# A change to a kernel

A Trainium2 kernel in Tile. Each change is traced through the code before it is run; then its result is given, and at the end why.

## The inputs

From the reference program:

~~~python
kernel_name = 'mk_decoder_postln_d2_seqx_r8_a44d4e'
~~~

The reference program's inputs, by name, type and shape:

~~~text
x: float32 [32, 128, 128]
ctx_1024: float32 [32, 128, 128]
mask_BxS2_bk0: bool [32, 128]
mask_Bx1xSxS2_ik1: int32 [32, 1, 128, 128]
L0_attn_Wk: float32 [128, 128]
L0_attn_Wv: float32 [128, 128]
L0_attn_Wr: float32 [128, 128]
L0_attn_Wo: float32 [128, 128]
L0_attn_spatial_decay: float32 [128]
L0_attn_spatial_first: float32 [128]
L0_attn_mix_k: float32 [128]
L0_attn_mix_v: float32 [128]
L0_attn_mix_r: float32 [128]
L0_xattn_sa_wq: float32 [128, 1024]
L0_xattn_sa_wk: float32 [128, 1024]
L0_xattn_sa_wv: float32 [128, 1024]
L0_xattn_sa_wo: float32 [1024, 128]
L0_xattn_sa_bo: float32 [128]
L0_xattn_ca_wq: float32 [128, 1024]
L0_xattn_ca_wk: float32 [128, 1024]
L0_xattn_ca_wv: float32 [128, 1024]
L0_xattn_ca_wo: float32 [1024, 128]
L0_xattn_ca_bo: float32 [128]
L0_xattn_ln1_g: float32 [128]
L0_xattn_ln1_b: float32 [128]
L0_xattn_ln2_g: float32 [128]
L0_xattn_ln2_b: float32 [128]
L0_xattn_ln3_g: float32 [128]
L0_xattn_ln3_b: float32 [128]
L0_xattn_fc1_w: float32 [128, 512]
L0_xattn_fc1_b: float32 [512]
L0_xattn_fc2_w: float32 [512, 128]
L0_xattn_fc2_b: float32 [128]
L0_ffn_norm_weight: float32 [128]
L0_ffn_gate_w: float32 [8, 128]
L0_ffn_w1: float32 [8, 256, 128]
L0_ffn_b1: float32 [8, 256]
L0_ffn_w2: float32 [8, 128, 256]
L0_ffn_b2: float32 [8, 128]
L1_attn_Wq: float32 [128, 128]
L1_attn_bq: float32 [128]
L1_attn_Wk: float32 [128, 128]
L1_attn_bk: float32 [128]
L1_attn_Wv: float32 [128, 128]
L1_attn_bv: float32 [128]
L1_attn_Wo: float32 [128, 128]
L1_attn_bo: float32 [128]
L1_xattn_Wq: float32 [128, 128]
L1_xattn_bq: float32 [128]
L1_xattn_Wk: float32 [128, 128]
L1_xattn_bk: float32 [128]
L1_xattn_Wv: float32 [128, 128]
L1_xattn_bv: float32 [128]
L1_xattn_Wo: float32 [128, 128]
L1_ffn_gate_w: float32 [8, 128]
L1_ffn_w1: float32 [8, 128, 448]
L1_ffn_w2: float32 [8, 448, 128]
L1_ffn_w3: float32 [8, 128, 448]
~~~

## The kernel

This version passes the check below. Parts that the changes do not touch are left out, as marked.

~~~python
from contextlib import ExitStack
import numpy as np
import concourse.bass as bass
import concourse.tile as tile
from concourse import mybir
from concourse.masks import make_identity
F32 = mybir.dt.float32
FR = mybir.dt.float32r
BF = mybir.dt.bfloat16
U8 = mybir.dt.uint8
I32 = mybir.dt.int32
AF = mybir.ActivationFunctionType
ALU = mybir.AluOpType
AX = mybir.AxisListType
PSUM = bass.MemoryType.PSUM
NEG = -3.4028234663852886e38
G = 4
GT = G * 128
SHIFT = {1: 0, 2: 0, 3: 4, 4: 0, 5: -24, 6: 8, 7: 0}
CUTS = 2
CAP = 40
W8 = 7
V9 = 5
WV = 24
VT = 15 * 9 + WV
BUFS = dict(big=5, v=8, qk=3, e=6, pt=4, xs=4, cs=5, xb=2, msk=2, res=2, x=4)
TAG = dict(y="x", rres="res", wstage="xs", sx="xs", sc="cs", mask0="msk", v="v", qk="qk", e="e", p="pt",
           o="big", wo="big", sot="x", sxb="xb", sres="res", ctx="res", fx="xs", fxb="v", fh="big", fres="res", x1="x", fres2="res", lt="res",
           mt="res", acc="xb", ct8="msk", mh="v", mres="res", parts="qk", stack="big", ob="v", ax="cs", at="pt", ar="pt",
           ap="e", ok="pt", ares="cs", oT="v", xwo="pt", mi="xb", m="msk", cx="xs", cc="v", xt="pt", xr="v", xp="e",
           xres="cs", pre="big", turn="xs", turnw="v", kT="xs", kh="x", kl="cs", hot="xs", d="big", w="e", hh="e", hl="qk",
           w2="pt", eo="big", kres="v", mx0="xs", mx1="cs", s0="msk", s1="xb", x="x")
# ... lines 33 to 39 stand in the diff
L6 = dict(pre=0, rope=2, v=3, part=5, spill=12, take=16, smax=19, mrow=19, mread=4, probs=29, values=30,
          norm=32, oproj=34, done=38)
L7 = dict(pre=1, one=2, v=3, part=4, spill=9, mask=13, take=13, probs=14, values=16, oproj=18, ln=22, done=24)
# ... lines 43 to 49 stand in the diff
    def __init__(self, get):
        self.get = get
    def __getitem__(self, k):
        return self.get()[k]
class Net:
    def __init__(self, ctx, tc, a, ngroups):
        self.ctx, self.tc, self.nc, self.a, self.ng = ctx, tc, tc.nc, a, ngroups
        nc = self.nc
        self.cst = ctx.enter_context(tc.tile_pool(name="cst", bufs=1))
        self.wp = ctx.enter_context(tc.tile_pool(name="wp", bufs=1))
        self.ps = ctx.enter_context(tc.tile_pool(name="ps", bufs=1, space=PSUM))
        self.sm = ctx.enter_context(tc.tile_pool(name="sm", bufs=3))
        self.dp = ctx.enter_context(tc.tile_pool(name="dp", bufs=1, space=bass.MemoryType.DRAM))
        self.hand = {}
        self.toturn, self.topv = [], []
        self.last = self.seen = self.pvz = self.dst = self.spare2 = None
        self.wk = ctx.enter_context(tc.tile_pool(name="wk", bufs=1))
        self.ident = self.cst.tile([128, 128], F32, name="ident")
        make_identity(nc, self.ident)
        self.identb = self.cst.tile([128, 128], BF, name="identb")
        nc.gpsimd.tensor_copy(self.identb, self.ident)
        self.mhalf = self.cst.tile([128, G], F32, name="mhalf")
        nc.gpsimd.memset(self.mhalf, -0.5)
        self.rev = self.cst.tile([128, 8], F32, name="rev")
        nc.gpsimd.iota(self.rev, [[-1, 8]], base=8, channel_multiplier=0,
                       allow_small_or_imprecise_dtypes=True)
    def pst(self, use):
        tag = BANK[use]
        return self.ps.tile([128, 512], F32, name=tag, tag=tag, bufs=BANKS[tag])
    def t(self, use, shape=None, dt=F32, p=128):
        tag = TAG[use]
        return self.wk.tile([p] + (shape or [GT]), dt, name=tag, tag=tag, bufs=BUFS[tag])
    def tok(self, tag):
        return self.t(tag, [G, 128])
    def row(self, key, n=128, pool=None):
        t = (pool or self.cst).tile([128, n], F32, name="row_" + key)
        self.nc.sync.dma_start(out=t, in_=self.a[key].partition_broadcast(128))
        return t
    def col(self, key, n=1, pool=None):
        t = (pool or self.cst).tile([128, n], F32, name="col_" + key)
        self.nc.sync.dma_start(out=t, in_=self.a[key])
        return t
    def w8(self, dt=F32):
        return self.wp.tile([128, 2064], dt, name="w8", tag="w8", bufs=W8)
    def load(self, dst, key, lo=0):
        n = dst.shape[-1]
        self.nc.sync.dma_start(out=dst, in_=self.a[key][:, lo:lo + n])
        return dst
    def halves(self, st, hi, lo):
        self.nc.scalar.copy(hi, st)
        self.nc.gpsimd.tensor_tensor(lo, st, hi.bitcast(F32), ALU.subtract)
    def split_slab(self, key, lo=0, n=1024, t=None):
        if t is None:
            t = self.w8(FR)
        hi, lw = t[:, 0:n], t[:, n:2 * n]
        for c in range(0, n, 512):
            m = min(512, n - c)
            st = self.wp.tile([128, 512], F32, name="wst", tag="wst", bufs=1)[:, :m]
            self.nc.sync.dma_start(out=st, in_=self.a[key][:, lo + c:lo + c + m])
            self.halves(st, hi[:, c:c + m], lw[:, c:c + m])
        return hi, lw
    def split(self, src, tag):
        nc = self.nc
        hi, lo = self.t(tag, dt=FR), self.t(tag, dt=FR)
        nc.scalar.copy(hi, src)
        nc.vector.tensor_tensor(lo, src, hi.bitcast(F32), ALU.subtract)
        return hi, lo
    def mm3(self, out, wh, wl, xh, xl):
        mm = self.nc.tensor.matmul
        mm(out=out, lhsT=wh, rhs=xh, start=True, stop=False)
        mm(out=out, lhsT=wh, rhs=xl, start=False, stop=False)
        mm(out=out, lhsT=wl, rhs=xh, start=False, stop=True)
    def block(self, calls, *waits):
        tc = self.tc
        def mm(out, lhsT, rhs, more):
            if more is None:
                return self.nc.tensor.transpose(out, lhsT, rhs)
            return self.nc.tensor.matmul(out=out, lhsT=lhsT, rhs=rhs, **more)
        dep = lambda i, of, kind: tc.add_manual_dep(
            i, of.name, mybir.DependencyInfo(kind, mybir.DependencyReason.DATA), reason="block")
        for n, (out, w, x, more) in enumerate(calls):
            if n == 0:
                i = mm(out, w, x, more)
                for z in waits:
                    dep(i.ins, z.ins, mybir.DependencyClass.Sync)
            else:
                with tc.high_priority():
                    i = mm(out, w, x, more)
            if self.last is not None:
                dep(i.ins, self.last.ins, mybir.DependencyClass.NoSync)
            self.last = i
    def joint(self, first=(), *waits, hold=True):
        turn = self.toturn.pop(0) if self.toturn and len(self.toturn) >= (3 if hold else 1) else None
        val = self.topv.pop(0) if self.topv and len(self.topv) >= (1 if hold else 1) else None
# ... lines 144 to 181 left out
    def ln(self, r, eps, gb=None, act=False, pool=False):
        nc = self.nc
        R = range(r.shape[1])
        st = self.sm.tile([128, G, 6], F32, name="bst")
# ... lines 186 to 195 left out
        def apply(x=None):
            if x is None:
                x = self.tok("y")
            if pool:
                for b in R:
                    nc.gpsimd.tensor_scalar(x[:, b, :], r[:, b, :], mv[:, b, 0:1], rs[:, b:b + 1], ALU.subtract, ALU.mult)
                for v, op in zip(gb or (), (ALU.mult, ALU.add)):
                    nc.gpsimd.tensor_tensor(x, x, v.unsqueeze(1).to_broadcast([128, len(R), 128]), op)
                return x
            for b in R:
                if act:
                    nc.scalar.activation(x[:, b, :], r[:, b, :], AF.Identity, bias=nm[:, b:b + 1], scale=rs[:, b:b + 1])
# ... lines 208 to 223 left out
    def rwkv_setup(self):
# ... lines 225 to 236 left out
        nc.scalar.activation(ew, v[:, 3:4], AF.Exp, scale=1.0 / 128)
# ... lines 238 to 240 left out
    def rwkv_parts(self, g, done, cuts=1):
        nc, a = self.nc, self.a
        st = {}
# ... lines 244 to 270 left out
        def proj(c):
# ... lines 272 to 276 left out
            for i in range(3):
# ... lines 278 to 283 left out
                elif i == 1:
                    nc.scalar.copy(st["v"][:, c], p)
                else:
                    nc.scalar.activation(st["er"][:, c], p, AF.Exp, scale=-1.0)
# ... lines 288 to 322 left out
    def xattn_w(self, n, i):
# ... lines 324 to 336 left out
        t = self.t("wo", [2, 1024], FR)
        w["wo"] = t[:, 0], t[:, 1]
        for c in range(0, 1024, 512):
            x = self.load(self.t("wstage"), f"{n}_wo", c)
            self.halves(x, *(t[:, c:c + 512] for t in w["wo"]))
        w["bo"] = self.row(f"{n}_bo")
        return w
    def xattn_units(self, g, getw, kv, done):
        nc = self.nc
        w = Later(getw)
        st = {}
        def load():
            st["x"] = self.hand.pop(g) if g in self.hand else self.getx(g)
# ... lines 350 to 353 left out
        def pre():
            st["xh"], st["xl"] = self.split(self.xT_ps(st.pop("x")), "sx")
            st["kh"], st["kl"] = self.split(st.pop("c"), "sc") if kv else (st["xh"], st["xl"])
            msk = self.t("mask0")
            nc.gpsimd.tensor_scalar(msk, st.pop("mu"), NEG, 0.0, ALU.mult, ALU.add)
            st["msk"] = msk
            st["v"] = {}
        def vproj(half, b):
# ... lines 362 to 366 left out
            (nc.scalar.copy if b % 2 else nc.vector.tensor_copy)(v, vp)
            st["v"][half, b] = v
        def proj(p):
# ... lines 370 to 374 left out
            nc.scalar.copy(qt, qp)
# ... lines 376 to 379 left out
        def scores(p):
            qt, kt = st.pop(("q", p))
# ... lines 382 to 384 left out
            for b in range(G):
                t = slice(b * 128, (b + 1) * 128)
                for h in range(2):
                    r = slice(h * 64, h * 64 + 64)
                    first.append((s[h][:, t], qt[r, t], kt[r, t], dict(start=True, stop=True)))
            self.joint(first, self.seen)
            es = []
            for h in range(2):
# ... lines 393 to 402 left out
                for b in range(G):
                    t = slice(b * 128, (b + 1) * 128)
                    nc.scalar.activation(e[:, t], e[:, t], AF.Exp, bias=nm[:, b:b + 1], scale=0.125,
# ... lines 406 to 408 left out
                i = nc.gpsimd.tensor_tensor(e3, e3, ri.unsqueeze(2).to_broadcast([128, G, 128]), ALU.mult)
# ... lines 410 to 414 left out
            def copies():
                ts = [self.t("p") for _ in range(2)]
                for h in range(2):
                    for z in range(2):
                        d = ts[h].rearrange("p (b z i) -> p b z i", z=2, i=64)[:, :, z, :]
                        s_ = pts[z][:, h * 256:h * 256 + 256].rearrange("p (b i) -> p b i", i=64)
                        last = (nc.vector.tensor_copy if h else nc.scalar.copy)(d, s_)
                self.topv.append((last, lambda: pv(p, lambda h, b: ts[h][:, b * 128:b * 128 + 128]), lambda: keep(p)))
            self.toturn.append((i, turns, copies))
        def pv(p, pt):
            o = st["o", p] = self.pst("pv")
            calls = []
            for b in range(G):
                t = slice(b * 128, (b + 1) * 128)
                for h in range(2):
                    c = (p % 4) * 128 + h * 64
                    calls.append((o[h * 64:h * 64 + 64, t], st["v"][p // 4, b][:, c:c + 64], pt(h, b),
                                  dict(start=True, stop=True)))
            return calls
        def keep(p):
            o = st.pop(("o", p))
# ... lines 436 to 438 left out
            nc.scalar.copy(hi, o)
# ... lines 440 to 442 left out
        def bias():
            x = st.pop("x")
            st["xb"] = self.tok("sxb")
            nc.gpsimd.tensor_tensor(st["xb"], x, w["bo"].unsqueeze(1).to_broadcast([128, G, 128]), ALU.add)
        def oproj(p):
            out = self.pst("oproj")
            n = 0
            for q in range(p - PER + 1, p + 1):
                hi, lo = (st["ot", q // 2][:, q % 2, z, :] for z in range(2))
                wh, wl = (t[:, q * 128:(q + 1) * 128] for t in w["wo"])
                for a_, b_ in ((wh, hi), (wl, hi), (wh, lo)):
                    nc.tensor.matmul(out=out, lhsT=a_, rhs=b_, start=n == 0, stop=n == 3 * PER - 1)
                    n += 1
            if p < PER:
                st["of"] = self.t("sot")
                nc.scalar.copy(st["of"], out)
            else:
                nc.vector.tensor_tensor(st["of"], out, st["of"], ALU.add)
        def final():
            of = st.pop("of")
# ... lines 463 to 469 left out
        for p in range(8):
# ... lines 471 to 481 left out
            if p % PER == PER - 1:
# ... lines 483 to 499 left out
    def fc_parts(self, g, getw, done):
        nc = self.nc
        w = Later(getw)
        st = {}
        def load():
            st["x"] = self.getx(g)
        def pre():
# ... lines 507 to 509 left out
            nc.gpsimd.tensor_tensor(xb, x, w["b2"].unsqueeze(1).to_broadcast([128, G, 128]), ALU.add)
# ... lines 511 to 535 left out
    def top2(self, v):
        nc, sm = self.nc, self.sm
        n = v.shape[1]
        e8 = [128, n, 8]
        rev = self.rev.unsqueeze(1).to_broadcast(e8)
        oh, mx = [], []
        for i in range(2):
# ... lines 543 to 545 left out
            nc.vector.tensor_tensor(eq, v, m.unsqueeze(2).to_broadcast(e8), ALU.is_equal)
# ... lines 547 to 550 left out
            nc.vector.tensor_tensor(o, eq, c.unsqueeze(2).to_broadcast(e8), ALU.is_equal)
# ... lines 552 to 558 left out
    def logits(self, gw, xh, xl, lg):
# ... lines 560 to 563 left out
        nc.scalar.copy(lt, lp[0:8, :])
# ... lines 565 to 586 left out
    def moe_units(self, g, getw, done):
        nc, sm = self.nc, self.sm
        w = Later(getw)
        st = {}
        def load():
            st["x"] = self.getx(g)
        def pre():
            x = st.pop("x")
# ... lines 595 to 607 left out
            nc.scalar.activation(th, tp, AF.Copy, scale=w["nw"])
# ... lines 609 to 613 left out
        def route():
# ... lines 615 to 620 left out
            nc.scalar.activation(th, d, AF.Tanh, scale=0.5)
# ... lines 622 to 625 left out
            nc.vector.tensor_tensor(c, o1, p[:, 0, :].unsqueeze(2).to_broadcast([128, G, 8]), ALU.mult)
            nc.vector.tensor_tensor(o2, o2, p[:, 1, :].unsqueeze(2).to_broadcast([128, G, 8]), ALU.mult)
            nc.vector.tensor_tensor(c, c, o2, ALU.add)
            st["c"] = c
        def turn_c():
# ... lines 631 to 635 left out
            nc.scalar.copy(ct, tp[0:8, :])
# ... lines 637 to 642 left out
                f = slice(k % 8 * 128, k % 8 * 128 + 128)
                hp = self.pst("hid")
                self.mm3(hp, hi[:, f], lo[:, f], *st["t"])
                h = self.t("mh")
                nc.scalar.activation(h, hp, AF.Gelu, bias=w["b1"][:, k:k + 1])
                hs.append(h)
            st["h", e] = hs
        def outp(e):
            hs = st.pop(("h", e))
            o = self.pst("outp").rearrange("p (b d) -> p b d", d=128)
            acc, c = st["acc"], st["c"]
            for b in range(G):
                for i in range(2):
                    k = e * 2 + i
                    nc.tensor.matmul(out=o[:, b, :], lhsT=hs[i][:, b * 128:(b + 1) * 128],
                                     rhs=w["w2"][:, k * 128:k * 128 + 128], start=i == 0, stop=i == 1)
            for b in range(G):
                nc.vector.scalar_tensor_tensor(acc[:, b, :], o[:, b, :], c[:, b, e:e + 1], acc[:, b, :],
                                               ALU.mult, ALU.add)
        def post():
            o = self.pst("b2").rearrange("p (b d) -> p b d", d=128)
            for b in range(G):
                nc.tensor.matmul(out=o[:, b, :], lhsT=st["ct"][:, b * 128:(b + 1) * 128], rhs=w["b2"],
                                 start=True, stop=True)
            res = self.tok("mres")
            nc.vector.tensor_tensor(res, o, st["acc"], ALU.add)
            st["ln"] = self.ln(res, 1e-5)
        units = []
        for e in range(8):
            u = [(L5["hid"], lambda e=e: hid(e)), (L5["outp"], lambda e=e: outp(e))]
            if e == 0:
                u = [(L5["load"], load), (L5["pre"], pre), (L5["route"], route), (L5["turn"], turn_c)] + u
            if e == 7:
                u += [(L5["post"], post), (L5["done"], lambda: done(st["ln"]()))]
            units.append(u)
        return units
    def parts3(self, q, p, r, rev=False):
        nc = self.nc
        i, j, k = p[::-1] if rev else p
        nc.gpsimd.tensor_scalar(i, q, 1.0, 0.0, ALU.mult, ALU.add)
        nc.gpsimd.tensor_tensor(r, q, i, ALU.subtract)
        nc.gpsimd.tensor_scalar(j, r, 1.0, 0.0, ALU.mult, ALU.add)
        nc.gpsimd.tensor_tensor(k, r, j, ALU.subtract)
    def scratch(self, k):
        if self.dst is None:
            self.dst = []
            for i in range(3):
                d = self.dp.tile([64, 2, 8, 2, GT], BF, name=f"d_st{i}")
                self.nc.sync.dma_start(out=d[48:64], in_=self.a["pad_bf"])
                self.dst.append(d)
        return self.dst[k % 3]
    def parts(self):
        return self.t("parts", [3, 2, GT], BF)
    def spill(self, k, p):
        dma = self.nc.sync.dma_start
        d = self.scratch(k)
        rows = lambda lo, n: d[lo * 8:(lo + n) * 8].rearrange("(a d) r q z t -> (d r q) a z t", d=8)
        dma(out=rows(0, 3), in_=p)
        for z in range(2):
            dma(out=rows(3, 2)[:, :, z, :], in_=p[:, z:z + 2, z, :])
        dma(out=rows(5, 1)[:, 0], in_=p.rearrange("p a z t -> p (a z) t")[:, 0:6:5, :])
        return d
    def stack(self, d, h, n, slab=False):
        if slab:
            s = self.wp.tile([128, 4128], BF, name="w8", tag="w8", bufs=W8)
            s = s[:, 0:8 * GT].rearrange("p (q z t) -> p q z t", q=4, z=2)
        else:
            s = self.t("stack", [4, 2, GT], BF)
        for par in range(2):
            self.nc.sync.dma_start(out=s[par * 64:par * 64 + n], in_=d[0:n, par, h * 4:h * 4 + 4])
        return s
    def pad9(self):
        self.v9 = []
        t = self.w8()
        self.more9(t[:, 768:2064])
        return t[:, 0:768]
    def more9(self, t):
        for k in range(min(t.shape[1] // VT, V9 * G - len(self.v9))):
            c = t[:, k * VT:k * VT + VT]
            v = c[:, 0:144].rearrange("p (h c) -> p h c", c=9)
            self.nc.gpsimd.memset(v[:, :, 8:9], 1.0)
            self.nc.gpsimd.memset(c[:, 144:VT], 0.0)
            self.v9.append((v, c))
    def values9(self, j, v, ps, ob, last):
        nc = self.nc
        pq, at = j // 4, j % 2
        o = self.bank()
        calls = []
        for par in range(2):
            c = (at * 2 + par) * 128
            for k in range(4):
                h = 2 * (pq * 4 + k) + par
                calls.append((o[k * 32:k * 32 + WV, c:c + 128], v[:, h * 9:h * 9 + WV], ps[par][:, k * 128:(k + 1) * 128],
                              dict(start=True, stop=True, tile_position=(0, k * 32))))
        self.block(calls, last)
        ob = ob or self.t("ob")
        nc.scalar.copy(ob[:, pq * 256:pq * 256 + 256], o[:, at * 256:at * 256 + 256])
        return ob
    def bank(self):
        if self.pvz is None:
            self.pvz = self.pst("bank")
            self.nc.vector.memset(self.pvz, 0.0)
        return self.pvz
    def v9proj(self, g, b, kh, kl, wh, wl, bv):
        vp = self.pst("v9")
        t = slice(b * 128, (b + 1) * 128)
        self.mm3(vp[:, 0:128], kh[:, t], kl[:, t], wh, wl)
        k = (g + 1) % V9 * G + b
        if k >= len(self.v9):
            self.more9(self.w8())
        v, c = self.v9[k]
        h8 = lambda t: t.rearrange("p (h d) -> p h d", d=8)
        self.nc.vector.tensor_tensor(v[:, :, 0:8], h8(vp[:, 0:128]), h8(bv), ALU.add)
        return c
    def att_w(self):
        w = {}
        w["w"] = self.split_slab("a1_w", 0, 640)
        self.w9 = c = self.pad9()
        for i, k in enumerate(("wo", "cos", "sin", "bv", "bo")):
            w[k] = c[:, i * 128:(i + 1) * 128]
            src = self.a["a1_" + k]
            self.nc.sync.dma_start(out=w[k], in_=src.partition_broadcast(128) if k[0] == "b" else src)
        w["b"] = self.col("a1_b", 4)
        return w
    def att_units(self, g, getw, done):
        nc, sm = self.nc, self.sm
        w = Later(getw)
        st = {}
        b3 = lambda t: t.rearrange("p (b s) -> p b s", s=128)
        bc = lambda t: t.unsqueeze(1).to_broadcast([128, G, 128])
        def load():
            st["x"] = self.getx(g)
        def pre():
            st["xh"], st["xl"] = self.split(self.xT_ps(st.pop("x")), "ax")
        def rope(i, half):
            n = 2 * i + 1 - half
            f = slice(n * 128, n * 128 + 128)
            qp = self.pst("rope")
            self.mm3(qp, w["w"][0][:, f], w["w"][1][:, f], st["xh"], st["xl"])
            t = self.t("at")
            nc.vector.scalar_tensor_tensor(b3(t), b3(qp), w["b"][:, n:n + 1], bc(w["cos" if half else "sin"]),
                                           ALU.add, ALU.mult)
            if half:
                nc.gpsimd.tensor_tensor(t, t, st.pop(("t", i)), ALU.add)
            st["t", i] = t
        def part(i):
            if i == 0:
                st["p"] = self.parts()
            self.parts3(st.pop(("t", i)), [st["p"][:, a, i, :] for a in range(3)], self.t("ar"), i == 1)
        def spill():
            st["d"] = self.spill(g, st.pop("p"))
        def take(h):
            st["s", h] = self.stack(st["d"], h, 50, g > 1 and h == 0)
        def vproj(b):
            st["v", b] = self.v9proj(g, b, st["xh"], st["xl"], w["w"][0][:, 512:640], w["w"][1][:, 512:640], w["bv"])
        def cross(j, l):
            h, b = j // 4, j % 4
            t = slice(b * 128, b * 128 + 128)
            sk = st["s", h]
            s = [self.pst("cross1" if l else "cross0") for _ in range(2)]
            calls = []
            for k in range(4):
                for par in range(2):
                    p = slice(par * 64, par * 64 + 48 + 2 * l)
                    calls.append((s[par][:, k * 128:(k + 1) * 128], sk[p, k, l, t],
                                  sk[p, k, 1 - l, t], dict(start=True, stop=True)))
            self.block(calls)
            return s
        def smax(j):
            h, b = j // 4, j % 4
            s = cross(j, 0)
            if j == 0:
                st["mx"] = sm.tile([128, 2, 2, 4, G], F32, name="amx", bufs=3)
            for par in range(2):
                nc.vector.reduce_max(st["mx"][:, h, par, :, b],
                                     s[par].rearrange("p (k j) -> p k j", j=128), AX.X)
        def mrow(h):
            tp = self.pst("mrow")
            nc.tensor.transpose(tp[0:32, 0:128], st["mx"][:, h].rearrange("p a q b -> p (a q b)"), self.ident)
            p = sm.tile([32, 2, 128], BF, name="m2", bufs=2)
            nc.scalar.activation(p[:, 0, :], tp[0:32, 0:128], AF.Copy, scale=-1.0)
            nc.vector.scalar_tensor_tensor(p[:, 1, :], tp[0:32, 0:128], -1.0, p[:, 0, :], ALU.mult, ALU.subtract)
            st["m", h] = p
        def mwrite(h):
            d = self.dp.tile([2, 32, 128], BF, name="d_m", tag="d_m", bufs=4)
            nc.sync.dma_start(out=d.rearrange("a r i -> r a i"), in_=st.pop(("m", h)))
            st["m", h] = d
        def mread(h):
            d = st.pop(("m", h))
            for par in range(2):
                nc.sync.dma_start(out=st["s", h][par * 64 + 48:par * 64 + 50, :, 0, :],
                                  in_=d[:, par * 16:par * 16 + 16, :].rearrange("a (q b) i -> a q (b i)", b=G))
        def probs(j):
            s = cross(j, 1)
            st["p", j] = []
            for par in range(2):
                p = self.t("ap")
                st["last", j] = nc.scalar.activation(p, s[par], AF.Exp, scale=8 ** -0.5)
                st["p", j].append(p)
        def values(j):
            st["ob", j % 4] = self.values9(j, st["v", j % 4], st.pop(("p", j)), st.get(("ob", j % 4)),
                                           st.pop(("last", j)))
        def norm(b):
            ob = st.pop(("ob", b))
            tp = self.pst("norm")
            for s in range(4):
                nc.tensor.transpose(tp[:, s * 128:(s + 1) * 128], ob[:, s * 128:(s + 1) * 128], self.ident)
            tv = tp.rearrange("p (h c) -> p h c", c=32)
            r = sm.tile([128, 16], F32, name="ar")
            nc.vector.reciprocal(r, tv[:, :, 8])
            if b == 0:
                st["ok"] = self.t("ok", [G, 16, 8])
            nc.vector.tensor_tensor(st["ok"][:, b], tv[:, :, 0:8], r.unsqueeze(2).to_broadcast([128, 16, 8]), ALU.mult)
        def again():
            st["x"] = self.getx(g)
        def bias():
            st["res"] = self.tok("ares")
            nc.gpsimd.tensor_tensor(st["res"], st.pop("x"), bc(w["bo"]), ALU.add)
        def oproj():
            tp = self.pst("oT")
            for b in range(G):
                nc.tensor.transpose(tp[:, b * 128:(b + 1) * 128], st["ok"][:, b].rearrange("p h d -> p (h d)"),
                                    self.ident)
            oT = self.t("oT")
            nc.scalar.copy(oT, tp)
            o = self.pst("aout").rearrange("p (b d) -> p b d", d=128)
            for b in range(G):
                nc.tensor.matmul(out=o[:, b, :], lhsT=oT[:, b * 128:(b + 1) * 128], rhs=w["wo"],
                                 start=True, stop=True)
            res = st.pop("res")
            nc.vector.tensor_tensor(res, o, res, ALU.add)
            st["ln"] = self.ln(res, 1e-5, act=True)
        units = []
        for j in range(8):
            h = j // 4
            u = [(L6["smax"], lambda j=j: smax(j)), (L6["probs"], lambda j=j: probs(j), 2),
                 (L6["values"], lambda j=j: values(j), 1)]
            if j == 0:
                u += [(0, load), (L6["pre"], pre), (L6["spill"], spill)]
                u += [(L6["v"] + 2 * b, lambda b=b: vproj(b)) for b in range(G)]
                for i in range(2):
                    u += [(L6["rope"] + 4 * i, lambda i=i: rope(i, 0)), (L6["rope"] + 2 + 4 * i, lambda i=i: rope(i, 1)),
                          (L6["part"] + 4 * i, lambda i=i: part(i))]
            if j % 4 == 0:
                u.append((L6["take"], lambda h=h: take(h)))
            if j % 4 == 3:
                m = L6["mrow"]
                u += [(m, lambda h=h: mrow(h)), (m + 2, lambda h=h: mwrite(h)), (m + L6["mread"], lambda h=h: mread(h))]
            if h:
                u.append((L6["norm"], lambda b=j % 4: norm(b)))
            if j == 5:
                u += [(L6["norm"] - 2, again), (L6["norm"], bias)]
            if j == 7:
                o = L6["oproj"]
                u += [(o, oproj), (L6["done"], lambda: done(st["ln"](), nc.scalar))]
            units.append([p if len(p) > 2 else (*p, -p[0]) for p in u])
        return units
    def xat_w(self):
        w = {}
        if not hasattr(self, "wx"):
            self.wx = self.w8(FR)
        w["w"] = self.split_slab("x1_w", 0, 384, self.wx[:, 1024:1792])
        w["wo"] = self.load(self.t("xwo"), "x1_wo")
        self.nc.gpsimd.tensor_scalar(w["wo"], w["wo"], 0.5 * 8 ** -0.5, 0.0, ALU.mult, ALU.add)
        w["bv"] = (self.w9 if hasattr(self, "w9") else self.pad9())[:, 640:768]
        self.nc.sync.dma_start(out=w["bv"], in_=self.a["x1_bv"].partition_broadcast(128))
        w["b"] = self.col("x1_b", 2)
        return w
    def xat_units(self, g, getw, done):
        nc = self.nc
        w = Later(getw)
        st = {}
        b3 = lambda t: t.rearrange("p (b s) -> p b s", s=128)
        def load():
            st["x"] = self.getx(g)
            st["c"] = self.ctx_load(g)
        def mload():
            st["mi"] = self.t("mi", [G, 128], I32)
            nc.sync.dma_start(out=st["mi"], in_=self.a["mask1"][:, g * G:(g + 1) * G, :])
        def mask():
            st["m"] = self.t("m", [G, 128], BF)
            nc.vector.tensor_scalar(st["m"], st.pop("mi"), 0.0, -1e9, ALU.is_equal, ALU.mult)
        def pre():
            st["xh"], st["xl"] = self.split(self.xT_ps(st.pop("x")), "cx")
            st["kh"], st["kl"] = self.split(st.pop("c"), "cc")
        def one(i, xh, xl):
            f = slice(i * 128, i * 128 + 128)
            qp = self.pst("one")
            self.mm3(qp, w["w"][0][:, f], w["w"][1][:, f], xh, xl)
            t1 = self.t("xt")
            nc.scalar.activation(t1, qp, AF.Identity, bias=w["b"][:, i:i + 1])
            st["t", i] = t1
        def part(i):
            if i == 0:
                st["p"] = self.parts()
            self.parts3(st.pop(("t", i)), [st["p"][:, a, i, :] for a in range(3)], self.t("xr"), i == 1)
        def spill():
            st["d"] = self.spill(g + self.ng, st.pop("p"))
        def take(h):
            st["s", h] = self.stack(st["d"], h, 48)
        def vproj(b):
            st["v", b] = self.v9proj(g + self.ng, b, st["kh"], st["kl"], w["w"][0][:, 256:384], w["w"][1][:, 256:384],
                                     w["bv"])
        def probs(j):
            h, b = j // 4, j % 4
            t = slice(b * 128, b * 128 + 128)
            s = [self.pst("silu1" if j % 2 else "silu0") for _ in range(2)]
            for par in range(2):
                nc.tensor.matmul(out=s[par], lhsT=self.identb,
                                 rhs=st["m"][:, b, :].unsqueeze(1).to_broadcast([128, 4, 128]), start=True, stop=False)
            calls = []
            for k in range(4):
                for par in range(2):
                    r = slice(par * 64, par * 64 + 48)
                    calls.append((s[par][:, k * 128:(k + 1) * 128], st["s", h][r, k, 1, t], st["s", h][r, k, 0, t],
                                  dict(start=False, stop=k == 3)))
            self.block(calls)
            ps = []
            for par in range(2):
                p = self.t("xp")
                nc.scalar.activation(p, s[par], AF.Tanh, scale=0.5 * 8 ** -0.5)
                st["last", j] = nc.vector.scalar_tensor_tensor(p, p, 1.0, s[par], ALU.add, ALU.mult)
                ps.append(p)
            st["p", j] = ps
        def values(j):
            st["ob", j % 4] = self.values9(j, st["v", j % 4], st.pop(("p", j)), st.get(("ob", j % 4)),
                                           st.pop(("last", j)))
        def oproj(b):
            ob = st.pop(("ob", b))
            if b == 0:
                st["op"] = self.pst("xout").rearrange("p (b d) -> p b d", d=128)
            for s in range(4):
                nc.tensor.matmul(out=st["op"][:, b, :], lhsT=ob[:, s * 128:(s + 1) * 128],
                                 rhs=w["wo"][:, s * 128:(s + 1) * 128], start=s == 0, stop=s == 3)
            if b == G - 2:
                st["x"] = self.getx(g)
            if b == G - 1:
                res = self.tok("xres")
                nc.vector.tensor_tensor(res, st["op"], st["x"], ALU.add)
                st["ln"] = self.ln(res, 1e-5)
        units = []
        for j in range(8):
            u = [(L7["probs"], lambda j=j: probs(j), 2), (L7["values"], lambda j=j: values(j), 1)]
            if j == 0:
                u += [(0, load), (L7["pre"], pre), (L7["spill"], spill), (L7["mask"] - 2, mload), (L7["mask"], mask)]
                u += [(L7["v"] + b, lambda b=b: vproj(b)) for b in range(G)]
                for i in range(2):
                    u += [(L7["one"] + 2 * i, lambda i=i: one(i, *((st["kh"], st["kl"]) if i else (st["xh"], st["xl"])))),
                          (L7["part"] + 2 * i, lambda i=i: part(i))]
            if j % 4 == 0:
                u.append((L7["take"], lambda h=j // 4: take(h)))
            if j > 3:
                u.append((L7["oproj"], lambda b=j % 4: oproj(b)))
            if j == 7:
                u += [(L7["ln"], lambda: st.update(y=st["ln"]())), (L7["done"], lambda: done(st["y"]))]
            units.append([p if len(p) > 2 else (*p, -p[0]) for p in u])
        return units
    def cap_w(self):
        nc = self.nc
        w = {}
        w["g"] = self.gate_w("m1_gate")
        w["w2"] = self.dp.tile([4, 128, 2, 1024], F32, name="d_w2")
        w["d13"] = self.dp.tile([7, 128, 2, 1024], F32, name="d_w13")
        w["tri"] = self.cst.tile([128, 128], BF, name="tri")
        nc.sync.dma_start(out=w["tri"], in_=self.a["tri"])
        w["slot"] = self.cst.tile([128, 8, CAP], F32, name="slot")
        nc.gpsimd.iota(w["slot"], [[0, 8], [1, CAP]], base=1, channel_multiplier=0,
                       allow_small_or_imprecise_dtypes=True)
        w["w13"] = []
        return w
    def presplit(self, key, i, d):
        nc = self.nc
        t = self.t("pre", [2, 1024], FR)
        for c in range(0, 1024, 512):
            st = self.wp.tile([128, 512], F32, name="wst", tag="wst", bufs=1)
            nc.sync.dma_start(out=st, in_=self.a[key][:, i * 1024 + c:i * 1024 + c + 512])
            self.halves(st, t[:, 0, c:c + 512], t[:, 1, c:c + 512])
        nc.gpsimd.dma_start(out=d[i], in_=t.bitcast(F32))
    def cap_w13(self, w, i):
        t = self.w8(FR)[:, 0:2048].rearrange("p (z c) -> p z c", z=2)
        self.nc.sync.dma_start(out=t.bitcast(F32), in_=w["d13"][i])
        w["w13"].append((t[:, 0, :], t[:, 1, :]))
    def turn(self, c, use):
        nc = self.nc
        tp = self.pst(use)
        for k in range(3):
            n = min(3, 8 - 3 * k) * CAP
            nc.tensor.transpose(tp[0:n, k * 128:k * 128 + 128], c[:, k * 3 * CAP:k * 3 * CAP + n], self.ident)
        t = self.t(use, [384])
        nc.scalar.copy(t[0:3 * CAP, 0:256], tp[0:3 * CAP, 0:256])
        nc.vector.tensor_copy(t[0:2 * CAP, 256:384], tp[0:2 * CAP, 256:384])
        return t
    def cap_sg(self, sg, getw, done):
        nc, sm = self.nc, self.sm
        w = Later(getw)
        st = {}
        NB = 2 * G
        e8 = lambda t: t.unsqueeze(2).to_broadcast([128, NB, 8])
        def load(i):
            st["x", i] = self.getx(2 * sg + i)
        def pre(i):
            x = st.pop(("x", i))
            st["T", i] = self.split(self.xT_ps(x), "kT")
            xf = x.rearrange("p b d -> p (b d)")
            xh = self.t("kh", dt=FR)
            xl = self.t("kl", dt=FR)
            nc.scalar.copy(xh, xf)
            nc.gpsimd.tensor_tensor(xl, xf, xh.bitcast(F32), ALU.subtract)
            st["k", i] = xh, xl
        def logit(i):
            if i == 0:
                st["lg"] = sm.tile([128, NB, 8], F32, name="r_lg", bufs=1)
            self.logits(w["g"], *st.pop(("T", i)), st["lg"][:, i * G:(i + 1) * G, :])
        def route():
            lg = st.pop("lg")
# ... lines 1058 to 1081 left out
        def onehot(bb):
            d = self.t("hot", [8, CAP], FR)
            nc.vector.tensor_tensor(d, w["slot"], st["pos"][:, bb, :].unsqueeze(2).to_broadcast([128, 8, CAP]),
                                    ALU.is_equal)
            return d
        def dispatch(bb):
# ... lines 1088 to 1091 left out
            for z, part in enumerate(st["k", i]):
                p = self.pst("disp1" if z else "disp0")[:, 0:8 * CAP]
                nc.tensor.matmul(out=p, lhsT=part[:, b * 128:(b + 1) * 128], rhs=d, start=True, stop=True)
                for lo, n in ((0, 4), (4, 4)) if z else ((0, 6), (6, 2)):
                    k = z * 8 + lo
                    (nc.vector.tensor_copy if z else nc.scalar.copy)(
                        st["d"][k // 6][:, k % 6:k % 6 + n, bb, :],
                        p[:, lo * CAP:(lo + n) * CAP].rearrange("p (e c) -> p e c", c=CAP))
        def weigh(bb):
            c = self.t("w", [8, CAP])
            nc.vector.tensor_tensor(c, onehot(bb).bitcast(F32),
                                    st["pr"][:, bb, :].unsqueeze(2).to_broadcast([128, 8, CAP]), ALU.mult)
# ... lines 1104 to 1109 left out
        def hid(e, fs):
            xh, xl = (st["d"][k // 6][:, k % 6].rearrange("p b c -> p (b c)") for k in (e, 8 + e))
            for f in fs:
# ... lines 1113 to 1122 left out
                nc.scalar.activation(s, p1[:, 0:N], AF.Silu)
# ... lines 1124 to 1128 left out
                nc.scalar.copy(hh, s)
# ... lines 1130 to 1135 left out
        def outp(e):
            if e == 0:
                st["eo"] = [self.t("eo", [G, 8, CAP]) for q in range(2)]
            w2 = st.pop(("w2", e))
            o = self.pst("eo" if sg else "eo0")
            hs = st.pop(("h", e))
# ... lines 1142 to 1153 left out
        def combine(bb):
# ... lines 1155 to 1158 left out
            ct = st.pop(("ct", bb))
# ... lines 1160 to 1165 left out
            if b == G - 1:
                st["ln", i] = self.ln(st.pop(("res", i)), 1e-5)
        def post(i):
            done(2 * sg + i, st.pop(("ln", i))())
        return dict(load=load, pre=pre, logit=logit, route=route, dispatch=dispatch, weigh=weigh, hid=hid, w2load=w2load,
                    outp=outp, combine=combine, post=post)
    def cap_units(self, nsg, getw, done):
        D = L8["start"]
        P = [dict(self.cap_sg(sg, getw, done), first=sg == 0) for sg in range(nsg)]
# ... lines 1175 to 1214 left out
def build(tc, a, ngroups=8, first=0, last=8):
    with ExitStack() as ctx:
# ... lines 1217 to 1219 left out
        on = lambda k: first <= k < last
        put = lambda k, g: lambda x, queue=None: n.putx(g, x, k == last - 1, queue)
# ... lines 1222 to 1231 left out
        def place(us, at, step=1):
            for i, u in enumerate(us):
                for lag, f, *rank in u:
                    items.append((at + (i + lag) * step, rank[0] if rank else lag, f))
        def ahead(at, f):
            if at < 0:
                f()
            else:
                items.append((at, 0, f))
        N = 8 * ngroups
        first_unit = {}
        at = 0
        for k in range(1, 8):
            if on(k):
                first_unit[k] = at = max(at + SHIFT[k], 0)
                at += {3: 0 if on(4) else N + 8, 7: 0}.get(k, N)
# ... lines 1248 to 1295 left out
def prep(i):
# ... lines 1297 to 1334 left out
    heads = np.array([2 * (pq * 4 + k) + par for pq in range(2) for par in range(2) for k in range(4)])
# ... lines 1336 to 1348 left out
    wo = np.zeros((4, 4, 32, 128), f)
    wo[:, :, :8] = i["L1_xattn_Wo"].T[rows].reshape(4, 4, 8, 128)
    d["x1_wo"] = c(wo.reshape(4, 128, 128).transpose(1, 0, 2).reshape(128, 512))
# ... lines 1352 to 1374 left out
~~~

## The check

Each version is built for the chip and then run in the instruction-level simulator with its race detector on. The run must end, and the outputs must be finite and agree with the reference within bounds. A version can fail by a data race, a semaphore race, a deadlock, NaN or inf, wrong values, a read of memory that it has not written, or a refusal by the build. The simulator fills memory that was never written with NaN and refuses most reads of bytes that still belong to an earlier tile. Tile gives a tile its slot at its first write; tiles of one tag take their slots in the order in which the code first writes them, while other ready work may be reordered; a deadlock over slots is found when the kernel is built.

## Change 1, to the kernel above

~~~diff
--- before.py
+++ after.py
@@ -33,7 +33,7 @@
 BANKS = dict(mm=3, S=2, PT=2, PV=1)
 BANK = dict(xT="PT", rproj="mm", rout="mm", vproj="mm", q="mm", k="mm", scores="S", pT="PT", pv="PV",
             oproj="mm", back="mm", fc1="mm", fc2="S", logits="mm", logitsT="PT", cT="PT", hid="mm", outp="S", b2="PT", bank="PV",
-            v9="mm", rope="mm", cross0="mm", cross1="S", mrow="PT", norm="PT", oT="S", aout="PT", one="mm", silu0="mm",
+            v9="PT", rope="mm", cross0="mm", cross1="S", mrow="PT", norm="PT", oT="PT", aout="PT", one="mm", silu0="mm",
             silu1="S", xout="PT", turn="PT", turnw="PT", count="PT", disp0="S", disp1="mm", h1="mm", h3="S", h13="mm", eo="PT",
             eo0="PT", comb="mm")
 L5 = dict(load=-2, pre=0, route=0, hid=4, outp=5, turn=5, post=6, done=7)
@@ -43,7 +43,7 @@
 L8 = dict(pre=3, logit=4, route=8, load=7, start=11)
 FC = dict(load=-11, pre=-10, fc1=-8, fc2=-7, post=-6, done=-5)
 AHEAD = {2: 8, 3: 32, 4: 24, 5: 20, 6: 40, 7: 164}
-PER = 4
+PER = 8
 DRAIN = 4
 LAG = dict(pre=1, proj=2, v0=3, v1=6, scores=3, pv=6, oproj=8)
 class Later:
~~~

### Trace

1. The diff, hunk by hunk. Hunk 1: `BANK["v9"]` goes from "mm" (3 banks) to "PT" (2), and `BANK["oT"]` from "S" (2) to "PT". The PSUM total stays 3+2+2+1 = 8 banks. Hunk 2: `PER` goes from 4 to 8. This alters `oproj` in `xattn_units`: its firing rule, its range, its stop flag and its first/else branch. It also alters how long tag "big" (bufs 5), holding the "o" tiles, keeps them.

2. `oT` in PT. `tp = self.pst("oT")` takes four transposes, `nc.scalar.copy(oT, tp)` reads it, and `aout` then takes PT too. Can the pair lock two slots? `tp` is released by the copy, which needs only a "v" slot, while `aout` needs `oT` from that copy. With two slots both fit at once.

3. `v9` in PT. `vp[:, 0:128]` receives three matmuls, start on the first, and one vector add into `v` evacuates it. Layer 7's `xout` keeps a PT slot from b=0 to b=3, so v9, norm, mrow and transposes pass through the other. Does a v9 release depend on xout? The add writes ring entry `(g + 1) % V9 * G + b`, 20 entries, whose old readers are `values9` blocks of five groups earlier. Those need the PV bank, not PT. It closes on the ring index.

4. `oproj` values at PER 8. `if p % PER == PER - 1` fires only at p=7; `range(p - PER + 1, p + 1)` is 0..7, giving 24 matmuls, start at n=0 and stop at n=23. `if p < PER` holds for 7, so `st["of"]` is created by the scalar copy and the else branch never runs. `final` pops it once. Each pair's hi/lo and wo slices are covered, so the sum is complete and the values agree.

5. Lifetime of the "ot" tiles. `st["ot", q // 2][:, q % 2, z, :]` means one tile per two p, four per group, tag "big". Formerly ot0 and ot1 were read at p=3; now all four wait for p=7. `w["wo"]` also sits in "big" for the whole layer, so wo plus four is exactly 5. What else lives there?

6. `xattn_w(n, i)` is parameterised, and `AHEAD` has 4: 24. Layer 3 is the FC part, sharing its start with layer 4 (`3: 0 if on(4)`), so layers 2 and 4 look like the two attentions. With N=64 and SHIFT[3]=4, layer 4's weights load near unit 44 of layer 2, with layer 2's wo still live. Then 2 wo + ot0, ot1, ot2 fill five slots. "fh" uses the same tag during layer 4. Even before the second wo, the next group's ot0 meets wo plus four.

7. Can ot3 get a slot? Its first write is around `keep(6)`. A release of ot0 needs the q=0,1 matmuls of `oproj(7)`, later in the code. These do not read ot3, so reordering could rescue it, if `out = self.pst("oproj")` can get an "mm" bank ahead of time.

8. Follow what is stuck. `keep(6)` reads `st["o", 6]`, the only PV bank, so pv(7) cannot start. `block` chains every joint block through `self.last`, so later scores stay behind pv(7). pv(7) is the last reader of the half-1 v tiles. Tag "v" has 8 slots: four half-1 of this group and four half-0 of the next. LAG v1=6 puts the next group's half-1 vproj at units 14 onward, and `oproj(7)` is at 7+9=16. Those vproj outputs occupy "mm" banks and wait for v slots. Projections at lag 2 likewise wait for "qk" (3 slots) freed by scores.

9. "mm" tiles are first written in code order, so the oproj tile stands behind these. If two vproj banks and one projection bank are held, all three are taken: oproj waits for mm, mm for pv(7), pv(7) for `keep(6)`, and `keep(6)` for ot0. That closes a cycle. The placement lines 471 to 481 and `joint` are left out, so exact positions cannot be confirmed.

10. Weighing: values and PSUM groups hold, and the tag moves close. The faults are slot pressure only: five "big" slots against at least six live tiles, with in-order tags blocking the rescue. The forecast is a slot deadlock found at the build; a pass needs the scheduler to pull oproj's early matmuls ahead.

Verdict before the run: it deadlocks (chance of passing: 27 in 100).

### Result

The version deadlocked.

~~~text
DeadlockException: Deadlock detected!
Tile wst_11545 (needed by I-11546, InstDMACopy from kernel.py::108) is waiting for a slot of tag 'wst' (without tag= or offset=, a tile's tag is its name) of pool 'wp' (bufs=1); all of that tag's slots are held by wst_10697.
Tile w8_10696 (needed by I-10699, InstTensorCopy from kernel.py::99) is waiting for a slot of tag 'w8' (without tag= or offset=, a tile's tag is its name) of pool 'wp' (bufs=7); all of that tag's slots are held by w8_202, w8_203, w8_204, w8_6016, w8_6025, w8_6034, w8_85.
Tile mu8_8562 (needed by I-8563, InstDMACopy from kernel.py::353) is waiting for a slot of tag 'mu8' (without tag= or offset=, a tile's tag is its name) of pool 'sm' (bufs=1); all of that tag's slots are held by mu8_7724.
Tile big_6658 (needed by I-6659, InstTensorCopy from kernel.py::439) is waiting for a slot of tag 'big' (without tag= or offset=, a tile's tag is its name) of pool 'wk' (bufs=5); all of that tag's slots are held by big_229, big_5967, big_6043, big_6240, big_6453.
Tile msk_7860 (needed by I-7861, InstTensorScalarPtr from kernel.py::358) is waiting for a slot of tag 'msk' (without tag= or offset=, a tile's tag is its name) of pool 'wk' (bufs=2); all of that tag's slots are held by msk_6184, msk_7022.
Tile v_6785 (needed by I-6786, InstTensorCopy from kernel.py::367) is waiting for a slot of tag 'v' (without tag= or offset=, a tile's tag is its name) of pool 'wk' (bufs=8); all of that tag's slots are held by v_5911, v_6006, v_6146, v_6279, v_6492, v_6498, v_6594, v_6600.
Tile PV_6708 (needed by I-6733, InstMatmult from kernel.py::127) is waiting for a slot of tag 'PV' (without tag= or offset=, a tile's tag is its name) of pool 'ps' (bufs=1); all of that tag's slots are held by PV_6619.
Tile mm_6982 (needed by I-6983, InstMatmult from kernel.py::454) is waiting for a slot of tag 'mm' (without tag= or offset=, a tile's tag is its name) of pool 'ps' (bufs=3); all of that tag's slots are held by mm_6781, mm_6876, mm_6976.
[cut]
~~~

## Trying a fix

Steps 5 to 9 found it: `big_6658`, at line 439 in `keep`, finds five slots held; `mm_6982`, line 454 in `oproj`, and `PV_6708` wait too. A repair can free attention outputs after four pairs; `PER = 4` does that, without a sixth 8 KiB slot. The bank moves stay.

~~~diff
--- before.py
+++ after.py
@@ -44,5 +44,5 @@
 FC = dict(load=-11, pre=-10, fc1=-8, fc2=-7, post=-6, done=-5)
 AHEAD = {2: 8, 3: 32, 4: 24, 5: 20, 6: 40, 7: 164}
-PER = 8
+PER = 4
 DRAIN = 4
 LAG = dict(pre=1, proj=2, v0=3, v1=6, scores=3, pv=6, oproj=8)
~~~

With `PER = 4`, `oproj(3)` reads and releases the first two output tiles before the later pairs need theirs, as in the passing kernel, and the second half is added in `st["of"]`. The remaining risk is the pair of bank moves, which the deadlock may have hidden: `v9`, `oT`, `aout`, `norm` and the long-lived `xout` share two PT slots. The `xout` tile takes only one of them, and the others are short-lived, so a pass is likely. Chance of passing: 85 in 100.

The patched version passed the check.

The run confirms that `PER = 4` ends the deadlock, and that the `v9` and `oT` moves pass together; neither was tested alone, and the patched version was not run on a chip. The patch cures the fault for the check by putting `PER` back to its value before the change, so it gives up the single 24-matmul sum. A sixth "big" slot is another place, its room unproven. "before the later pairs need theirs" rests on left-out placement; by `LAG`, pair 4 likely needs its tile before `oproj(3)`.

## Why change 1 failed

The deciding rule is in `BUFS` and in Tile's slot handling: "big" has 5 slots, and a sixth live tile waits until an earlier one has had its last reader. Before the change, the `oproj` of p = 3 was that last reader for the two tiles that hold p = 0 to 3, and by `LAG` it stood in the code before the `keep` of p = 6, which takes the fourth tile. With `PER = 8` the only `oproj` is that of p = 7. It is the last reader of all four tiles and comes after that `keep`, and its own "mm" bank waits behind banks that need the stalled `keep`.

On a chip. The build stops while the instructions are being ordered, so no program exists and nothing reaches a chip.

The trace in hindsight. Steps 5 to 9 decided it. The printed waits show the five held "big" slots and the waits of `keep`, of the next PV tile and of `oproj`; which tile belongs to which pair, and the links between the waits, are read from the code. Step 6 most likely names the wrong layers: `L5` to `L8` serve `moe_units`, `att_units`, `xat_units` and the `cap` layer, which fits k = 4 to 7, so layer 4 is the MoE part and the two attentions are layers 1 and 2. The second `wo` would then be layer 2's, loaded under `AHEAD` 2: 8 near unit 56 of layer 1, not near unit 44 of layer 2. The slot count of step 6 does not depend on this.

Several points rest on left-out lines: the preload time in step 6, "units 14 onward" in step 8, and step 9's "two vproj banks and one projection bank". The message ties one of the three banks to a vproj, through the waiting "v" tile; the kinds of the other two are not printed.

The result settles step 7's doubt: the accumulator did not get a bank ahead of time. The patched version keeps the moves of `v9` and `oT` and passed, so the conclusions of steps 2 and 3, that these moves bring no deadlock, hold in the check.

To carry over. When a change makes one accumulation read more tiles before it releases any, count every live tile of that tag, including weights preloaded for a later layer. Then check whether the accumulator's own bank waits on the stalled writer.
